# A change to a kernel

A Trainium2 kernel in raw Bass. Each change is traced through the code before it is run; then its result is given, and at the end why.

## The inputs

From the reference program:

~~~python
kernel_name = 'mk_xattn_ffn_d1_seqx_r2_4f4bd9'
~~~

The reference program's inputs, by name, type and shape:

~~~text
x: float32 [8, 512, 2048]
ctx_4096: float32 [8, 512, 2048]
L0_ffn_A_w: float32 [512, 2048]
L0_ffn_B_w: float32 [2048, 512]
L0_ffn_Wq_w: float32 [16, 2048]
L0_ffn_keys: float32 [64, 16]
~~~

## The kernel

This version passes the check below. Parts that the changes do not touch are left out, as marked.

~~~python
from contextlib import ExitStack
import numpy as np
import concourse.bass as bass
from concourse import mybir
F32 = mybir.dt.float32
F32R = mybir.dt.float32r
ALU = mybir.AluOpType
ACT = mybir.ActivationFunctionType
B, L, D = 8, 512, 2048
P = 128
CH = 512
GPB = D // CH
# ... lines 13 to 18 left out
NFFN, EXPERTS, RANK, RDIM, TOPE = 512, 64, 8, 16, 16
# ... lines 20 to 22 left out
KD = D // P
KN = NFFN // P
# ... lines 25 to 28 left out
def transform_tables():
# ... lines 30 to 64 left out
    for par in range(2):
        for fn in (cos, sin):
            for half in range(2):
# ... lines 68 to 75 left out
                elif half == 0:
# ... lines 77 to 104 left out
def build_program(nc, x, ctx, a_w, b_w, wq_w, keys, tables, out):
    with ExitStack() as st:
        place = [st]
        def sb(name, shape, dt=F32):
            return place[0].enter_context(nc.sbuf_tensor(name, shape, dt))
# ... lines 110 to 114 left out
        def sem(name):
            return st.enter_context(nc.semaphore(name))
        ident, pace = sb("ident", [P, P]), sb("pace", [P, 32])
        bn_x, norm_x = sb("bn_x", [P, LT, GPB, 6]), [sb(f"norm_x{n}", [P, LT, 2]) for n in range(2)]
        rstd2, shift2 = sb("rstd2", [P, TT]), sb("shift2", [P, TT])
        early = ExitStack()
        place[0] = early
        xfs, v_cyc, v_neg = [None, None], [None, None], [None, None]
        xfs[0], half_fold, stat_in = sb("xf0", [P, 4, CH]), sb("half_fold", [P, 4, CH]), sb("stat_in", [P, LT, CH])
        xfs[1], vf = sb("xf1", [P, 4, CH]), sb("vf", [P, 4, CH])
        fwd, v_last = sb("fwd", [P, 13, P]), sb("v_last", [P, CH])
        v_cyc[0], v_neg[0] = sb("v_cyc0", [P, 6, CH]), sb("v_neg0", [P, 6, CH])
        p_f, lags = sb("p_f", [P, 4, CH]), sb("lags", [P, 2, L])
        e, pick = sb("e", [P, CT, L]), sb("pick", [P, CT, L])
        v_neg[1], v_cyc[1] = sb("v_neg1", [P, 6, CH]), sb("v_cyc1", [P, 6, CH])
        w_hi, w_lo = sb("w_hi", [P, LT, CH], F32R), sb("w_lo", [P, LT, CH], F32R)
        wts_hi, wts_lo = sb("wts_hi", [P, 16, P], F32R), sb("wts_lo", [P, 16, P], F32R)
        prod = sb("prod", [P, 2, 4, CH])
        r_f, back = sb("r_f", [P, 8, CH]), sb("back", [P, 12, P])
        att_sb = sb("att_sb", [P, 4, CH])
        ones, rstd, shift = sb("ones", [P, 2]), sb("rstd", [P, LT]), sb("shift", [P, LT])
        consts = sb("consts", [P, 1 + LT])
        top, exp_top = sb("top", [P, CT, 16]), sb("exp_top", [P, CT, TOPK])
        neg_max, exp_sum, inv_sum = sb("neg_max", [P, CT]), sb("exp_sum", [P, CT]), sb("inv_sum", [P, CT])
        evac_ps = [ps(f"evac{s}", [P, CH]) for s in range(2)]
        lag_ps = [ps(f"lag{s}", [P, L]) for s in range(2)]
        pair_ps = ps("pair", [P, 4, CH])
        early.close()
        place[0] = st
        rows = [sb(f"rows{n}", [P, D]) for n in range(2)]
        xin, cin = sb("xin", [P, D // 2]), sb("cin", [P, D // 2])
# ... lines 146 to 153 stand in the diff
        score_exp, gate = sb("score_exp", [P, EXPERTS]), sb("gate", [P, EXPERTS])
        zg = sb("zg", [P, NFFN])
        zt_hi, zt_lo = sb("zt_hi", [P, KN, P], F32R), sb("zt_lo", [P, KN, P], F32R)
        b_in = under("b_in", [P, 4, KN, 512])
        b_lo, b_hi = sb("b_lo", [P, 4, KN, 512], F32R), sb("b_hi", [P, 4, KN, 512], F32R)
        tp_ps = [ps(f"tp{n}", [P, 4, P]) for n in range(2)]
        z_ps, sc_ps, zt_ps = ps("z", [P, NFFN]), ps("score_sums", [P, 512]), ps("zt", [P, KN, P])
        out_ps = [ps(f"out{n}", [P, 512]) for n in range(2)]
        start_loaded, tables_loaded, fwd_loaded, tables_split = (
            sem("start_loaded"), sem("tables_loaded"), sem("fwd_loaded"), sem("tables_split"))
        stat_loaded, stat_used = sem("stat_loaded"), sem("stat_used")
        norm_step, root_done, norm_ready = sem("norm_step"), sem("root_done"), sem("norm_ready")
        consts_set = sem("consts_set")
        x_loaded = [sem(f"x_loaded{n}") for n in range(2)]
        v_loaded, last_loaded, normed = sem("v_loaded"), sem("last_loaded"), sem("normed")
        x_half, x_ready, v_half, v_ready = sem("x_half"), sem("x_ready"), sem("v_half"), sem("v_ready")
        evac_ready, evac_act, evac_dve, minus_done = sem("evac_ready"), sem("evac_act"), sem("evac_dve"), sem("minus_done")
        dc_ready, dc_put = sem("dc_ready"), sem("dc_put")
        w_hi_done, w_lo_done = sem("w_hi_done"), sem("w_lo_done")
        pair_ready, prod_ready, add_done = sem("pair_ready"), sem("prod_ready"), sem("add_done")
        lag_ready, odd_copied, corr_summed = sem("lag_ready"), sem("odd_copied"), sem("corr_summed")
        topk_step, exp_done, inv_done, picked = sem("topk_step"), sem("exp_done"), sem("inv_done"), sem("picked")
        weighted, w_folded = sem("weighted"), sem("w_folded")
        even_copied, att_done, stored = sem("even_copied"), sem("att_done"), sem("stored")
        rows_loaded = [[sem(f"rows_loaded{n}_{h}") for h in range(2)] for n in range(RING)]
        small_loaded, xin_loaded, out_stored = sem("small_loaded"), sem("xin_loaded"), sem("out_stored")
        cin_loaded, c_added = sem("cin_loaded"), sem("c_added")
        part_loaded = [sem(f"part_loaded{n}") for n in range(PARTS)]
# ... lines 182 to 188 stand in the diff
        z_ready, zg_ready, zt_ready, zt_hi_done, zt_lo_done = (
            sem("z_ready"), sem("zg_ready"), sem("zt_ready"), sem("zt_hi_done"), sem("zt_lo_done"))
        out_ready, out_taken = sem("out_ready"), sem("out_taken")
        x_t = x.rearrange("b (j p) d -> b p j d", p=P)
        ctx_t = ctx.rearrange("b (j p) d -> b p j d", p=P)
        att_t = out.rearrange("b (j p) d -> b p j d", p=P)
        x_halves = x.rearrange("b l d -> (b l) d").rearrange("(h p) d -> h p d", p=P // 2)
        out_quarters, out_eighths = (out.rearrange("b l d -> (b l) d").rearrange("(h p) d -> h p d", p=P // n) for n in (4, 8))
        out_halves = out.rearrange("b l d -> (b l) d").rearrange("(h p) d -> h p d", p=P // 2)
        def at_tile(arr, t, pieces=2):
            return arr[bass.ds(pieces * t, pieces)].rearrange("h p d -> (h p) d")
        def quarter(r, off):
            return (3 + r + off) % GPB, (3 + r + off) // GPB
        def at_group(arr, k, r, off):
            q, later = quarter(r, off)
            return arr[bass.ds(k + later, 1), :, :, q * CH:(q + 1) * CH].rearrange("o p j c -> (o p) j c")
        def turned(l):
            return (evac_ps[0][:], pair_ps[:, 2, :], pair_ps[:, 3, :], evac_ps[1][:])[l]
        def left_in(t):
            return evac_ps[t][:] if t < 2 else lag_ps[t - 2][:]
        def is_step(i, n):
            return isinstance(i, int) and i == n
        def evac_cyc(i, n):
            return n if is_step(i, 0) else 12 * i - 4 + n
        def evac_neg(i, n):
            return 4 + n if is_step(i, 0) else 12 * i + n
        def evac_wt(i, n):
            return 12 * i + 4 + n - (8 if is_step(i, GROUPS) else 0)
# ... lines 217 to 220 left out
        def pair_out(i, n):
            return 8 * i + n - (2 if is_step(i, GROUPS) else 0)
        def prod_x(i, n):
            return n if is_step(i, 0) else 6 * i - 4 + n
        def prod_w(i, n):
            return 6 * i - 2 + n - (2 if is_step(i, GROUPS) else 0)
# ... lines 227 to 244 left out
        HALVES = (slice(0, D // 2), slice(D // 2, D))
# ... lines 246 to 249 left out
        def tp_at(t, q):
            return 4 * t + q
        def out_at(t, q):
            return 4 * t + q
        def later_tile(u):
            return not (isinstance(u, int) and u + 2 >= TT)
# ... lines 256 to 267 left out
        def _(sp):
# ... lines 269 to 292 left out
            def body(k, r, a, b, f, s):
                i = 4 * k + 3 + r
                if i + 2 < GROUPS:
                    sp.wait_ge(pair_ready, pair_x(i, 1) + 1)
# ... lines 297 to 332 left out
            def last_group(i):
                sp.wait_ge(stored, 16 * GPB)
                sp.wait_ge(pair_ready, pair_x(i - 1, 1) + 1)
                sp.wait_ge(stat_used, LT * (1 + GPB * (B - 1)))
                for h in range(2):
                    load_rows(0, 0, h)
                load_others(0, 0, 0)
                sp.wait_ge(v_ready, i + 1)
                for h in range(2):
                    load_rows(0, 1, h)
                sp.wait_ge(pair_ready, pair_x(i, 1) + 1)
                load_part(0)
                sp.wait_ge(evac_ready, evac_neg(i, 3) + 1)
                sp.wait_ge(dc_ready, i + 1)
                load_part(1)
                load_part(2)
                load_others(0, 0, 1)
                sp.wait_ge(prod_ready, prod_w(i, 3) + 1)
                sp.wait_ge(dc_put, i)
                load_part(3)
                load_others(0, 1, 0)
            def last_step(i):
                sp.wait_ge(evac_ready, evac_wt(i, 3) + 1)
                for h in range(2):
                    load_rows(0, 2, h)
                load_others(0, 1, 1)
                sp.wait_ge(prod_ready, prod_w(i, 1) + 1)
                for h in range(2):
                    load_rows(0, 3, h)
                sp.wait_ge(pair_ready, pair_w(i, 3) + 1)
# ... lines 363 to 370 stand in the diff
            steps(body)
            def tile_step(u, k, r, a, b, f):
                if later_tile(u) and not (isinstance(u, int) and u < 2):
                    sp.wait_ge(out_stored, 16 * (2 * u - 2))
                    load_rows(k, 3 + r, 1)
                if later_tile(u):
                    load_others(k, 3 + r, 1)
                if later_tile(u + 1):
                    load_others(k, 4 + r, 0)
                if is_step(u, 1):
                    sp.wait_ge(stored, 16 * GROUPS)
                if b:
                    store_half(u, r, 0)
                    if later_tile(u + 1):
                        sp.wait_ge(out_stored, 16 * (2 * u - 1))
                        load_rows(k, 4 + r, 0)
                    store_half(u, r, 1)
            each_tile(sp, tile_step)
            sp.wait_ge(out_stored, 2 * 16 * TT)
        @block.tensor
        def _(pe):
            def split_mm(out, lhs_hi, lhs_lo, rhs_hi, rhs_lo, start, stop):
                nc.tensor.matmul(out, lhs_hi, rhs_hi, start=start, stop=False)
                nc.tensor.matmul(out, lhs_hi, rhs_lo, start=False, stop=False)
                return nc.tensor.matmul(out, lhs_lo, rhs_hi, start=False, stop=stop)
            def turn_tile(t, q):
                if q == 0:
                    pe.wait_ge(xn_ready, t + 1)
# ... lines 399 to 407 stand in the diff
                def ctx_cyclic():
                    pe.wait_ge(v_ready, i + 1)
                    for n, fold in enumerate((0, 3, 2, 1)):
                        if n < 2:
                            if not is_step(i, 0):
                                pe.wait_ge(picked, CT * (i - 1) + n + 1)
                        else:
                            pe.wait_ge(evac_act, 6 * i + n - 1)
                        nc.tensor.matmul(evac_ps[n % 2][:], fwd[:, n, :], vf[:, fold, :], start=True, stop=True).then_inc(evac_ready, 1)
                def x_spectrum(n):
                    if n == 0:
                        pe.wait_ge(x_ready, i + 1)
                    if is_step(i, 1):
                        pe.wait_ge(prod_ready, prod_x(0, n) + 1)
                    elif not is_step(i, 0):
                        if n == 0:
                            pe.wait_ge(even_copied, i - 1)
                        else:
                            pe.wait_ge(att_done, i - 1)
                    for part, (t, fold) in enumerate(((4, 0), (1, 3)) if n == 0 else ((2, 2), (3, 1))):
                        last = nc.tensor.matmul(pair_ps[:, 2 * n + part, :], fwd[:, t, :], xfs[i % 2][:, fold, :], start=True, stop=True)
                    last.then_inc(pair_ready, 1)
                def ctx_negacyclic():
                    for n in range(4):
                        if n < 3:
                            pe.wait_ge(evac_act, 6 * i + 3 + n)
                        else:
                            pe.wait_ge(evac_dve, 2 * i + 1)
# ... lines 436 to 439 left out
                def turn_weights():
# ... lines 441 to 443 left out
                    for l in range(LT):
                        if l == 0 and a:
                            pe.wait_ge(evac_act, 6 * i + 6)
                        elif l == 1 and a:
                            pe.wait_ge(prod_ready, prod_x(i, 1) + 1)
                        elif l == 1:
                            pe.wait_ge(att_done, i - 1)
                        elif l == 3 and a:
                            pe.wait_ge(evac_dve, 2 * i + 2)
                        for t in range(CT):
                            last = nc.tensor.transpose(turned(l)[:, t * P:(t + 1) * P], pick[:, t, l * P:(l + 1) * P], ident[:])
                        last.then_inc(evac_ready, 1)
                def corr(tiles):
                    if is_step(i, 0):
                        pe.wait_ge(tables_loaded, 16 * 5)
                    pe.wait_ge(add_done, prod_x(i, 1) + 1)
                    for t in tiles:
                        if t >= 2:
                            pe.wait_ge(corr_summed, corr_at(i, t - 2, 1))
                        elif not is_step(i, 0):
                            pe.wait_ge(picked, CT * (i - 1) + 3 + t)
                        ch = slice(t * P, (t + 1) * P)
                        for part, cols in enumerate((slice(0, L // 2), slice(L // 2, L))):
                            for par in range(2):
                                last = nc.tensor.matmul(lag_ps[t % 2][:, cols], p_f[:, 2 * par + part, ch], lags[:, par, cols],
                                                        start=par == 0, stop=par == 1)
                        last.then_inc(lag_ready, 1)
                def weights_spectrum(n):
                    blk = W_BLOCKS[n]
                    if n >= 2:
                        pe.wait_ge(prod_ready, prod_w(i, n - 2) + 1)
                    elif a:
                        pe.wait_ge(prod_ready, prod_x(i, n) + 1)
                    elif n == 0:
# ... lines 478 to 483 left out
                    for part, first in sorted(enumerate((cos_in, sin_in)), key=lambda pf: pf[1]):
                        if n == 0:
                            pe.wait_ge(w_lo_done, LT * (i - 1) + first + 2)
                        for h in range(2):
                            t = 4 * blk + 2 * part + h
                            last = split_mm(pair_ps[:, 2 * (n % 2) + part, :], wts_hi[:, t, :], wts_lo[:, t, :],
                                            w_hi[:, first + h, :], w_lo[:, first + h, :], h == 0, h == 1)
                    last.then_inc(pair_ready, 1)
                def out_row(bank, n):
                    row = ((5, 7, 0), (4, 6, 1), (5, 7, 2), (4, 6, 3))[bank][n]
                    return nc.tensor.matmul(pair_ps[:, bank, :], back[:, 3 * bank + n, :], r_f[:, row, :], start=n == 0, stop=n == 2)
                if a:
                    ctx_cyclic()
                    x_spectrum(0)
                    x_spectrum(1)
                    ctx_negacyclic()
                if b:
                    turn_weights()
                if a:
                    corr((0, 1))
                if b:
                    for n in range(4):
                        weights_spectrum(n)
                if is_step(i, GROUPS):
                    turn_tile(0, 0)
                    turn_tile(0, 1)
                if a:
                    corr((2, 3))
                if b:
                    pe.wait_ge(prod_ready, prod_w(i, 2) + 1)
                    pe.wait_ge(add_done, prod_w(i, 1) + 1)
                    for bank in (0, 1):
                        out_row(bank, 0)
                        out_row(bank, 1)
                    pe.wait_ge(prod_ready, prod_w(i, 3) + 1)
                    for bank in (2, 3):
                        out_row(bank, 0)
# ... lines 521 to 550 stand in the diff
                    pe.wait_ge(zg_ready, u)
                    for m in range(KN):
# ... lines 553 to 566 stand in the diff
                def out_bank(q):
                    if is_step(u, 1) and q == 0:
                        pe.wait_ge(part_hi, PARTS)
                        pe.wait_ge(part_lo, PARTS)
                    if not (is_step(u, 1) and q < 2):
                        pe.wait_ge(out_taken, out_at(u - 1, q) - 1)
                    for m in range(KN):
                        last = split_mm(out_ps[q % 2][:], zt_hi[:, m, :], zt_lo[:, m, :],
                                        b_hi[:, q, m, :], b_lo[:, q, m, :], m == 0, m == KN - 1)
                    last.then_inc(out_ready, 1)
                if f:
                    turn_tile(u + 1, 0)
                    turn_tile(u + 1, 1)
                if b:
                    pe.wait_ge(zt_hi_done, u)
                    pe.wait_ge(zt_lo_done, u)
# ... lines 583 to 592 stand in the diff
            each_tile(pe, tile_step)
        @block.vector
        def _(dve):
            held = [0]
            def hold(sem_, value):
                dve.wait_ge(sem_, value)
                nc.vector.memset(pace[:, held[0] % 32:held[0] % 32 + 1], 0.0)
                held[0] += 1
            def statistics(src, q, n, tiles=range(LT)):
                for j in tiles:
                    op = nc.vector.bn_stats(bn_x[:, j, q, :], src[:, j, :])
                    if n is not None:
                        op.then_inc(stat_used, 1)
            def means(m):
                if not is_step(m, 0):
                    hold(norm_ready, NORM_OPS * m)
                for j in range(LT):
                    nc.vector.bn_aggr(norm_x[0][:, j, :], bn_x[:, j, :, :].rearrange("p g s -> p (g s)")).then_inc(norm_step, 1)
            def invert(m):
                dve.wait_ge(root_done, 3 * m + 3)
                nc.vector.reciprocal(norm_x[1][:, :, 1], norm_x[1][:, :, 1]).then_inc(norm_step, 1)
            dve.wait_ge(start_loaded, 16 * GPB)
            for q, buf in enumerate((e[:], pick[:], p_f[:], r_f[:, 4:8, :])):
                statistics(buf, q, None)
            nc.vector.memset(pace[:], 0.0).then_inc(stat_used, LT)
            hold(stat_used, LT)
            means(0)
            invert(0)
            mean2, root2, near2 = norm_x[0][:, 0, :], norm_x[1][:, 0, 0:1], norm_x[1][:, 0, 1:2]
            bn_x2 = bn_x[:, 0, :, :]
            def part_low(n):
                dve.wait_ge(part_hi, n + 1)
                nc.vector.tensor_tensor(part_of(n, a_lo, b_lo), part_of(n, a_in, b_in), part_of(n, a_hi, b_hi).bitcast(F32),
                                        ALU.subtract).then_inc(part_lo, 1)
            def tile_low(t, q):
                dve.wait_ge(tp_hi, tp_at(t, q) + 1)
                part = slice(4 * q, 4 * q + 4)
                nc.vector.tensor_tensor(xt[:, 1, part, :], tp_ps[q % 2][:], xt[:, 0, part, :].bitcast(F32),
                                        ALU.subtract).then_inc(tp_lo, 1)
            def half_statistics(t, slot, h):
                dve.wait_ge(x2_added, 2 * t + h + 1)
                for q in (2 * h, 2 * h + 1):
                    nc.vector.bn_stats(bn_x2[:, q, :], rows[slot][:, q * 512:(q + 1) * 512]).then_inc(stat2_step, 1)
            def tile_mean(t):
                hold(stat2_step, 9 * t + 4)
                nc.vector.bn_aggr(mean2, bn_x2.rearrange("p g s -> p (g s)")).then_inc(stat2_step, 1)
                dve.wait_ge(stat2_step, 9 * t + 5)
                nc.vector.tensor_scalar(root2, mean2[:, 1:2], EPS, None, ALU.add).then_inc(stat2_step, 1)
            def tile_normalizer(t):
                col = bass.ds(t, 1)
                dve.wait_ge(root2_done, t + 1)
                nc.vector.reciprocal(near2, near2).then_inc(stat2_step, 1)
                dve.wait_ge(stat2_step, 9 * t + 7)
                nc.vector.tensor_tensor(root2, root2, near2, ALU.mult).then_inc(stat2_step, 1)
                dve.wait_ge(stat2_step, 9 * t + 8)
                nc.vector.scalar_tensor_tensor(root2, root2, -0.5, near2, ALU.mult, ALU.mult).then_inc(stat2_step, 1)
                dve.wait_ge(stat2_step, 9 * t + 9)
                nc.vector.scalar_tensor_tensor(rstd2[:, col], root2, 1.5, near2, ALU.add, ALU.mult).then_inc(norm2_ready, 1)
                dve.wait_ge(norm2_ready, 2 * t + 1)
                nc.vector.scalar_tensor_tensor(shift2[:, col], mean2[:, 0:1], -1.0, rstd2[:, col],
                                               ALU.mult, ALU.mult).then_inc(norm2_ready, 1)
            def body(k, r, a, b, f, s):
                i = 4 * k + 3 + r
                cur, before = (r + 1) % 2, r % 2
                def products(idx, pair, vs, plus_one):
                    c_ps, s_ps = (pair_ps[:, 2 * pair + part, :].unsqueeze(1).broadcast_to((P, 2, CH)) for part in range(2))
                    slot = prod[:, pair, :, :]
                    if not (isinstance(idx, int) and idx < 2):
                        dve.wait_ge(add_done, idx - 1)
# ... lines 662 to 685 left out
                def topk(t, stage):
# ... lines 687 to 689 left out
                    elif stage == 1:
                        dve.wait_ge(topk_step, topk_at(i, t, 0))
                        op = nc.vector.tensor_scalar(neg_max[:, t:t + 1], top[:, t, 0:1], -1.0, None, ALU.mult)
                    elif stage == 2:
                        op = nc.vector.match_replace(pick[:, t, :], top[:, t, 0:8], e[:, t, :], NEG)
                    elif stage == 3:
                        hold(topk_step, topk_at(i, t, 2))
                        op = nc.vector.max(top[:, t, 8:16], pick[:, t, :])
                    elif stage == 4:
# ... lines 699 to 724 left out
                if a:
                    for n in range(2):
                        dve.wait_ge(pair_ready, pair_x(i, n) + 1)
# ... lines 728 to 763 left out
                if b:
                    for n in range(4):
                        blk = W_BLOCKS[n]
                        dve.wait_ge(pair_ready, pair_w(i, n) + 1)
# ... lines 768 to 773 left out
                        products(prod_w(i, n), n % 2, vs, blk < 2)
# ... lines 775 to 780 left out
                    tile_low(0, 1)
                    part_low(0)
                    tile_low(0, 2)
                    tile_low(0, 3)
                    part_low(1)
                    part_low(2)
                if a:
                    topk_stages((0, 1), range(6))
                    for t in (0, 1):
                        choose(t)
                    sums_of((2, 3))
                    topk_stages((2, 3), range(4))
                if is_step(i, GROUPS - 1):
                    choose_last()
                if b:
                    dve.wait_ge(even_copied, i)
                    dve.wait_ge(pair_ready, pair_out(i, 1) + 1)
                    nc.vector.tensor_tensor(att_sb[:, 0:2, :], att_sb[:, 2:4, :], pair_ps[:, 2:4, :], ALU.add)
                    nc.vector.tensor_tensor(att_sb[:, 2:4, :], att_sb[:, 2:4, :], pair_ps[:, 2:4, :], ALU.subtract).then_inc(att_done, 1)
                if a and not is_step(i, GROUPS - 1):
                    choose_last()
                if last_step:
                    part_low(3)
                    half_statistics(1, 1, 0)
                    half_statistics(1, 1, 1)
                    tile_mean(1)
                    tile_normalizer(1)
            steps(body)
# ... lines 809 to 815 stand in the diff
                    nc.vector.tensor_scalar(best_neg[:], best[:, 0:1], -1.0, None, ALU.mult).then_inc(route_step, 1)
                    nc.vector.match_replace(rest[:], best[:, 0:8], scores[:], NEG).then_inc(route_step, 1)
                    hold(route_step, 5 * u + 3)
                    nc.vector.max(best[:, 8:16], rest[:]).then_inc(route_step, 1)
                    hold(route_step, 5 * u + 4)
                    nc.vector.match_replace(rest[:], best[:, 8:16], rest[:], NEG).then_inc(route_step, 1)
                if b:
                    dve.wait_ge(zt_hi_done, u)
                    nc.vector.tensor_tensor(zt_lo[:], zt_ps[:], zt_hi[:].bitcast(F32), ALU.subtract).then_inc(zt_lo_done, 1)
                if a:
                    dve.wait_ge(gate_exp, 2 * u + 2)
                    nc.vector.reciprocal(gate_inv[:], gate_sum[:]).then_inc(gate_step, 1)
                    dve.wait_ge(gate_step, 2 * u + 1)
                    dve.wait_ge(route_step, 5 * u + 5)
                    nc.vector.tensor_scalar(gate[:], rest[:], NEG, gate_inv[:], ALU.is_equal, ALU.mult).then_inc(gate_step, 1)
                    dve.wait_ge(gate_step, 2 * u + 2)
                    nc.vector.tensor_tensor(gate[:], gate[:], score_exp[:], ALU.mult).then_inc(gate_ready, 1)
                if not b:
                    part_low(4)
                    part_low(5)
                if a:
                    dve.wait_ge(gate_ready, u + 1)
                    dve.wait_ge(z_ready, u + 1)
                    if b:
                        dve.wait_ge(zt_ready, u)
                    nc.vector.tensor_tensor(zg[:].rearrange("p (e r) -> p e r", r=RANK),
                                            z_ps[:].rearrange("p (e r) -> p e r", r=RANK),
                                            gate[:].unsqueeze(2).broadcast_to((P, EXPERTS, RANK)), ALU.mult).then_inc(zg_ready, 1)
# ... lines 844 to 864 left out
                    half_statistics(u + 2, (r + 3) % RING, 0)
                if later_tile(u):
                    half_statistics(u + 2, (r + 3) % RING, 1)
                    tile_mean(u + 2)
                add_out(2)
                add_out(3)
                if later_tile(u):
                    tile_normalizer(u + 2)
            each_tile(dve, tile_step)
        @block.scalar
        def _(act):
            def norm(k, r, off, tiles):
                for j in tiles:
                    t = slice(j, j + 1)
                    part = xfs[(3 + r + off) % 2][:, j, :]
                    nc.scalar.activation(part, part, ACT.Identity, bias=shift[:, t], scale=rstd[:, t]).then_inc(normed, 1)
            def norm_inputs(k, r, off):
                g = 4 * k + 3 + r + off
                act.wait_ge(x_loaded[g % 2], 16 * (g // 2 + 1))
                act.wait_ge(norm_ready, NORM_OPS * (k + quarter(r, off)[1]) + NORM_OPS)
            def root(m):
                mv, y = norm_x
                act.wait_ge(norm_step, NORM_STEPS * m + LT)
                nc.scalar.activation(y[:, :, 0], mv[:, :, 1], ACT.Identity, bias=consts[:, 0:1], scale=-0.5).then_inc(root_done, 1)
                nc.scalar.activation(mv[:, :, 0], mv[:, :, 0], ACT.Copy, scale=-1.0).then_inc(root_done, 1)
                act.wait_ge(root_done, 3 * m + 1)
                nc.scalar.activation(y[:, :, 1], y[:, :, 0], ACT.Sqrt, scale=-2.0).then_inc(root_done, 1)
            def part_high(n):
                act.wait_ge(part_loaded[n], 16)
                nc.scalar.activation(part_of(n, a_hi, b_hi), part_of(n, a_in, b_in), ACT.Copy).then_inc(part_hi, 1)
# ... lines 895 to 900 stand in the diff
            def norm_tile(t, slot):
                act.wait_ge(norm2_ready, 2 * t + 2)
                col = bass.ds(t, 1)
                nc.scalar.activation(xn[:], rows[slot][:], ACT.Identity, bias=shift2[:, col],
                                     scale=rstd2[:, col]).then_inc(xn_ready, 1)
            act.wait_ge(consts_set, 2)
            root(0)
            norm_inputs(-1, 1, 0)
            norm(-1, 1, 0, range(LT))
            def body(k, r, a, b, f, s):
                i = 4 * k + 3 + r
                cur, before = (r + 1) % 2, r % 2
                def evac_from(bank, n, dst):
                    act.wait_ge(evac_ready, n + 1)
                    nc.scalar.activation(dst, evac_ps[bank][:], ACT.Copy).then_inc(evac_act, 1)
                def minus(dst, src, n):
                    act.wait_ge(evac_act, n)
                    nc.scalar.activation(dst, src, ACT.Copy, scale=-1.0).then_inc(minus_done, 1)
                def weigh(g, t):
                    act.wait_ge(inv_done, CT * g + t + 1)
                    act.wait_ge(picked, CT * g + t + 1)
                    nc.scalar.activation(e[:, t, :], e[:, t, :], ACT.Copy, scale=inv_sum[:, t:t + 1]).then_inc(weighted, 1)
                def odd_copies(tiles):
                    for t in tiles:
                        act.wait_ge(lag_ready, CT * i + t + 1)
                        nc.scalar.activation(e[:, t, L // 2:L], lag_ps[t % 2][:, L // 2:L], ACT.Copy).then_inc(odd_copied, 1)
                def big_exp(g, t):
                    act.wait_ge(topk_step, topk_at(g, t, 2))
# ... lines 929 to 933 left out
                if a:
                    if b and not is_step(i, 1):
                        act.wait_ge(prod_ready, prod_w(i - 1, 3) + 1)
                    for part in range(2):
                        evac_from(part, evac_cyc(i, part), v_cyc[cur][:, part, :])
# ... lines 939 to 943 left out
                if a:
                    for part in range(2):
                        evac_from(part, evac_cyc(i, 2 + part), v_cyc[cur][:, 3 + part, :])
# ... lines 947 to 959 left out
                if is_step(i, 0):
                    act.wait_ge(tables_loaded, 16 * 5)
                    nc.scalar.activation(wts_hi[:].rearrange("p n m -> p (n m)"),
                                         r_f[:, 0:4, :].rearrange("p n c -> p (n c)"), ACT.Copy).then_inc(tables_split, 1)
                if b:
                    for l in range(LT):
                        act.wait_ge(evac_ready, evac_wt(i, l) + 1)
                        nc.scalar.activation(w_hi[:, l, :], turned(l), ACT.Copy).then_inc(w_hi_done, 1)
# ... lines 968 to 974 left out
                if is_step(i, GROUPS):
                    act.wait_ge(prod_ready, prod_w(i - 1, 3) + 1)
                    part_high(0)
                    part_high(1)
                    tile_root(0)
                    act.wait_ge(lag_ready, CT * GROUPS)
                    part_high(2)
                    act.wait_ge(prod_ready, prod_w(i, 1) + 1)
                    norm_tile(0, 0)
                    act.wait_ge(w_folded, 3 * CT * GROUPS)
                    part_high(3)
                if b:
                    act.wait_ge(add_done, prod_w(i, 2) + 1)
                    act.wait_ge(dc_ready, i)
                    nc.scalar.activation(r_f[0:1, 0, :], v_cyc[before][0:1, 0, :], ACT.Copy).then_inc(dc_put, 1)
                if a:
                    for t in (0, 1):
                        big_exp(i, t)
                    for t in (0, 1):
                        top_exp(i, t)
                    odd_copies((2, 3))
                    for t in (0, 1):
                        weigh(i, t)
                if is_step(i, GROUPS - 1):
                    for t in (2, 3):
                        big_exp(i, t)
                    for t in (2, 3):
                        top_exp(i, t)
                    for t in (2, 3):
                        weigh(i, t)
                if is_step(i, GROUPS):
                    act.wait_ge(prod_ready, prod_w(i, 3) + 1)
# ... lines 1007 to 1012 stand in the diff
                        act.wait_ge(stored, 16 * (i - 1))
# ... lines 1014 to 1027 stand in the diff
                if b:
                    act.wait_ge(zt_ready, u)
                    if not is_step(u, 1):
                        act.wait_ge(out_ready, out_at(u - 2, 3) + 1)
                    nc.scalar.activation(zt_hi[:], zt_ps[:], ACT.Copy).then_inc(zt_hi_done, 1)
                if a:
                    act.wait_ge(route_step, 5 * u + 3)
                    if b:
                        act.wait_ge(gate_ready, u)
                    nc.scalar.activation(score_exp[:], scores[:], ACT.Exp, bias=best_neg[:]).then_inc(gate_exp, 1)
                    act.wait_ge(route_step, 5 * u + 4)
                    nc.scalar.activation(best_exp[:], best[:], ACT.Exp, bias=best_neg[:], accum_out=gate_sum[:]).then_inc(gate_exp, 1)
                if not b:
                    act.wait_ge(pair_ready, pair_out(GROUPS, 1) + 1)
                    part_high(4)
                    part_high(5)
                if f:
                    for q in range(4):
# ... lines 1046 to 1051 stand in the diff
                    part_high(7)
                if later_tile(u):
                    tile_root(u + 2)
            each_tile(act, tile_step)
        @block.gpsimd
        def _(pool):
            def begin_fold_x(g):
                xf = xfs[g % 2]
                pool.wait_ge(normed, LT * g + LT)
                if g == 1:
                    pool.wait_ge(x_ready, 1)
                else:
                    pool.wait_ge(v_ready, max(g, 1))
                nc.gpsimd.tensor_tensor(half_fold[:, 0:2, :], xf[:, 0:4:2, :], xf[:, 1:4:2, :], ALU.add)
                nc.gpsimd.tensor_tensor(half_fold[:, 2:4, :], xf[:, 0:4:2, :], xf[:, 1:4:2, :], ALU.subtract).then_inc(x_half, 1)
            def end_fold_x(g):
                xf = xfs[g % 2]
                pool.wait_ge(x_half, g + 1)
                nc.gpsimd.tensor_tensor(xf[:, 0:2, :], half_fold[:, 0:4:2, :], half_fold[:, 1:4:2, :], ALU.add)
                nc.gpsimd.tensor_tensor(xf[:, 2:4, :], half_fold[:, 0:4:2, :], half_fold[:, 1:4:2, :], ALU.subtract).then_inc(x_ready, 1)
            def begin_fold_v(g):
                pool.wait_ge(v_loaded, 16 * g + 16)
                if not is_step(g, 0):
                    pool.wait_ge(x_ready, g + 1)
                nc.gpsimd.tensor_tensor(half_fold[:, 0:2, :], vf[:, 0:4:2, :], vf[:, 1:4:2, :], ALU.add)
            def end_fold_v(g):
                nc.gpsimd.tensor_tensor(half_fold[:, 2:4, :], vf[:, 0:4:2, :], vf[:, 1:4:2, :], ALU.subtract).then_inc(v_half, 1)
                pool.wait_ge(v_half, g + 1)
                nc.gpsimd.tensor_tensor(vf[:, 0:2, :], half_fold[:, 0:4:2, :], half_fold[:, 1:4:2, :], ALU.add)
                nc.gpsimd.tensor_tensor(vf[:, 2:4, :], half_fold[:, 0:4:2, :], half_fold[:, 1:4:2, :], ALU.subtract).then_inc(v_ready, 1)
            def add_products(idx, slot, dst):
                pool.wait_ge(prod_ready, idx + 1)
                nc.gpsimd.tensor_tensor(dst, prod[:, slot, 0:2, :], prod[:, slot, 2:4, :], ALU.add).then_inc(add_done, 1)
# ... lines 1085 to 1124 left out
            def body(k, r, a, b, f, s):
# ... lines 1126 to 1148 left out
                if b:
                    if not is_step(i, 1):
                        pool.wait_ge(pair_ready, pair_out(i - 1, 1) + 1)
                    for n in range(4):
                        blk = W_BLOCKS[n]
                        add_products(prod_w(i, n), n % 2, r_f[:, 2 * blk:2 * blk + 2, :])
# ... lines 1155 to 1170 left out
def laid_out(name, a):
    if name in _INS[:2]:
        return a[:, ROWS, :]
    if name == "L0_ffn_A_w":
        return a.reshape(NFFN, 4, 4, P).transpose(1, 3, 2, 0).reshape(4, P, D)
    if name == "L0_ffn_B_w":
        return a.reshape(4, 512, KN, P).transpose(0, 3, 2, 1).reshape(4, P, D)
    if name == "L0_ffn_Wq_w":
        wide = np.zeros((P, KD, 32), a.dtype)
        wide[:, :, :RDIM] = a.reshape(RDIM, KD, P).transpose(2, 1, 0)
        return wide.reshape(P, KD * 32)
    tall = np.zeros((4, 32, EXPERTS), a.dtype)
    tall[:, :RDIM] = a.T
    return tall.reshape(P, EXPERTS)
def kernel(**inputs):
# ... lines 1186 to 1198 left out
    out = nc.dram_tensor("out_0_dram", (B, L, D), _mybir.dt.float32, kind="ExternalOutput").ap()
# ... lines 1200 to 1202 left out
~~~

## The check

Each version is built for the chip and then run in the instruction-level simulator with its race detector on. The run must end, and the outputs must be finite and agree with the reference within bounds. A version can fail by a data race, a semaphore race, a deadlock, NaN or inf, wrong values, a read of memory that it has not written, or a refusal by the build. The simulator fills memory that was never written with NaN and refuses most reads of bytes that still belong to an earlier tile.

## Change 1, to the kernel above

~~~diff
--- before.py
+++ after.py
@@ -146,8 +146,8 @@
         a_in = under("a_in", [P, KD, NFFN])
         a_lo, a_hi = sb("a_lo", [P, KD, NFFN], F32R), sb("a_hi", [P, KD, NFFN], F32R)
         rows += [sb(f"rows{n}", [P, D]) for n in range(2, RING)]
-        xn, xt = sb("xn", [P, D]), sb("xt", [P, 2, KD, P], F32R)
-        wq, keys4, q_sb = sb("wq", [P, KD, 32]), sb("keys4", [P, EXPERTS]), sb("q_sb", [P, 2, P])
+        xn, xt, xt_full = sb("xn", [P, D]), sb("xt", [P, 2, KD, P], F32R), sb("xt_full", [P, 2, 4, P])
+        wq, keys4, q_sb = sb("wq", [P, KD, 32]), sb("keys4", [P, EXPERTS]), sb("q_sb", [P, P])
         best, best_neg, best_exp = sb("best", [P, TOPE]), sb("best_neg", [P, 1]), sb("best_exp", [P, TOPE])
         gate_sum, gate_inv = sb("gate_sum", [P, 1]), sb("gate_inv", [P, 1])
         scores, rest = sb("scores", [P, EXPERTS]), sb("rest", [P, EXPERTS])
@@ -182,7 +182,8 @@
         part_hi, part_lo = sem("part_hi"), sem("part_lo")
         x2_added, stat2_step, root2_done, norm2_ready = (
             sem("x2_added"), sem("stat2_step"), sem("root2_done"), sem("norm2_ready"))
-        xn_ready, tp_ready, tp_hi, tp_lo = sem("xn_ready"), sem("tp_ready"), sem("tp_hi"), sem("tp_lo")
+        xn_ready, tp_ready = sem("xn_ready"), sem("tp_ready")
+        tp_hi, tp_lo, tp_full = sem("tp_hi"), sem("tp_lo"), sem("tp_full")
         q_ready, q_copied, sc_ready, sc_copied = sem("q_ready"), sem("q_copied"), sem("sc_ready"), sem("sc_copied")
         route_step, gate_exp, gate_step, gate_ready = (
             sem("route_step"), sem("gate_exp"), sem("gate_step"), sem("gate_ready"))
@@ -363,8 +364,8 @@
                 sp.dma_start(wq[:].rearrange("p m r -> p (m r)"), wq_w).then_inc(small_loaded, 16)
                 sp.dma_start(keys4[:], keys).then_inc(small_loaded, 16)
                 load_part(4)
+                sp.wait_ge(add_done, prod_w(i, 3) + 1)
                 load_part(5)
-                sp.wait_ge(add_done, prod_w(i, 3) + 1)
                 load_part(6)
                 load_part(7)
                 load_others(0, 2, 0)
@@ -399,9 +400,22 @@
                 n = tp_at(t, q)
                 if not (isinstance(n, int) and n < 2):
                     pe.wait_ge(tp_lo, n - 1)
+                    pe.wait_ge(tp_full, n - 1)
                 for m in range(4):
                     last = nc.tensor.transpose(tp_ps[q % 2][:, m, :], xn[:, (4 * q + m) * P:(4 * q + m + 1) * P], ident[:])
                 last.then_inc(tp_ready, 1)
+            def queries(t, q):
+                if is_step(t, 0):
+                    if q == 0:
+                        pe.wait_ge(small_loaded, 32)
+                elif q == 0:
+                    pe.wait_ge(sc_copied, t)
+                    pe.wait_ge(q_copied, t)
+                pe.wait_ge(tp_full, tp_at(t, q) + 1)
+                for j in range(4):
+                    last = nc.tensor.matmul(sc_ps[32 * j:32 * j + 32, 0:P], wq[:, 4 * q + j, :], xt_full[:, q % 2, j, :],
+                                            start=q == 0, stop=q == 3)
+                last.then_inc(q_ready, 1)
             pe.wait_ge(fwd_loaded, 16)
             def body(k, r, a, b, f, s):
                 i = 4 * k + 3 + r
@@ -521,30 +535,22 @@
                         out_row(bank, 1)
                     if is_step(i, GROUPS):
                         turn_tile(0, 2)
+                        queries(0, 0)
                     pe.wait_ge(add_done, prod_w(i, 2) + 1)
                     pe.wait_ge(dc_put, i)
                     out_row(0, 2)
                     out_row(1, 2).then_inc(pair_ready, 1)
                     if is_step(i, GROUPS):
                         turn_tile(0, 3)
+                        queries(0, 1)
                     pe.wait_ge(add_done, prod_w(i, 3) + 1)
                     out_row(2, 2)
                     out_row(3, 2).then_inc(pair_ready, 1)
             steps(body)
             def tile_step(u, k, r, a, b, f):
                 if a:
-                    pe.wait_ge(tp_hi, tp_at(u, 3) + 1)
-                    pe.wait_ge(tp_lo, tp_at(u, 3) + 1)
-                    if is_step(u, 0):
-                        pe.wait_ge(small_loaded, 32)
-                    else:
-                        pe.wait_ge(sc_copied, u)
-                    for g in range(KD // 4):
-                        for j in range(4):
-                            kt = 4 * g + j
-                            last = nc.tensor.matmul(sc_ps[32 * j:32 * j + 32, 0:2 * P], wq[:, kt, :], xt[:, :, kt, :].bitcast(F32),
-                                                    start=g == 0, stop=g == KD // 4 - 1)
-                    last.then_inc(q_ready, 1)
+                    queries(u, 2)
+                    queries(u, 3)
                 if b:
                     if is_step(u, 1):
                         pe.wait_ge(att_done, GROUPS)
@@ -553,14 +559,15 @@
                         last = nc.tensor.transpose(zt_ps[:, m, :], zg[:, m * P:(m + 1) * P], ident[:])
                     last.then_inc(zt_ready, 1)
                 if a:
+                    pe.wait_ge(tp_hi, tp_at(u, 3) + 1)
+                    pe.wait_ge(tp_lo, tp_at(u, 3) + 1)
                     for kt in range(KD):
                         if is_step(u, 0) and kt % 4 == 0:
                             pe.wait_ge(part_hi, kt // 4 + 1)
                             pe.wait_ge(part_lo, kt // 4 + 1)
                         if kt == 4:
                             pe.wait_ge(q_copied, u + 1)
-                            nc.tensor.matmul(sc_ps[:, 2 * P:2 * P + EXPERTS], q_sb[:, 0, :], keys4[:], start=True, stop=False)
-                            nc.tensor.matmul(sc_ps[:, 2 * P:2 * P + EXPERTS], q_sb[:, 1, :], keys4[:], start=False, stop=True).then_inc(sc_ready, 1)
+                            nc.tensor.matmul(sc_ps[:, P:P + EXPERTS], q_sb[:], keys4[:], start=True, stop=True).then_inc(sc_ready, 1)
                         last = split_mm(z_ps[:], xt[:, 0, kt, :], xt[:, 1, kt, :], a_hi[:, kt, :], a_lo[:, kt, :],
                                         kt == 0, kt == KD - 1)
                     last.then_inc(z_ready, 1)
@@ -583,10 +590,12 @@
                     out_bank(0)
                 if f:
                     turn_tile(u + 1, 2)
+                    queries(u + 1, 0)
                 if b:
                     out_bank(1)
                 if f:
                     turn_tile(u + 1, 3)
+                    queries(u + 1, 1)
                 if b:
                     out_bank(2)
                     out_bank(3)
@@ -809,7 +818,7 @@
             def tile_step(u, k, r, a, b, f):
                 if a:
                     dve.wait_ge(sc_ready, u + 1)
-                    nc.vector.tensor_copy(scores[:], sc_ps[:, 2 * P:2 * P + EXPERTS]).then_inc(sc_copied, 1)
+                    nc.vector.tensor_copy(scores[:], sc_ps[:, P:P + EXPERTS]).then_inc(sc_copied, 1)
                     hold(sc_copied, u + 1)
                     nc.vector.max(best[:, 0:8], scores[:]).then_inc(route_step, 1)
                     dve.wait_ge(route_step, 5 * u + 1)
@@ -895,6 +904,11 @@
             def tile_high(t, q):
                 act.wait_ge(tp_ready, tp_at(t, q) + 1)
                 nc.scalar.activation(xt[:, 0, 4 * q:4 * q + 4, :], tp_ps[q % 2][:], ACT.Copy).then_inc(tp_hi, 1)
+            def tile_full(t, q):
+                n = tp_at(t, q)
+                if not (isinstance(n, int) and n < 2):
+                    act.wait_ge(q_ready, n - 1)
+                nc.scalar.activation(xt_full[:, q % 2, :, :], tp_ps[q % 2][:], ACT.Copy).then_inc(tp_full, 1)
             def tile_root(t):
                 act.wait_ge(stat2_step, 9 * t + 6)
                 nc.scalar.activation(norm_x[1][:, 0, 1:2], norm_x[1][:, 0, 0:1], ACT.Sqrt).then_inc(root2_done, 1)
@@ -1007,6 +1021,7 @@
                     act.wait_ge(dc_put, i)
                     for q in range(3):
                         tile_high(0, q)
+                        tile_full(0, q)
                 if b:
                     act.wait_ge(pair_ready, pair_out(i, 0) + 1)
                     if not is_step(i, 1):
@@ -1014,14 +1029,15 @@
                     nc.scalar.activation(att_sb[:, 2:4, :], pair_ps[:, 0:2, :], ACT.Copy).then_inc(even_copied, 1)
                 if is_step(i, GROUPS):
                     tile_high(0, 3)
+                    tile_full(0, 3)
                     tile_root(1)
             steps(body)
             def tile_step(u, k, r, a, b, f):
                 if a:
-                    act.wait_ge(q_ready, u + 1)
+                    act.wait_ge(q_ready, 4 * u + 4)
                     if b:
                         act.wait_ge(sc_ready, u)
-                    nc.scalar.activation(q_sb[:].rearrange("p s t -> p (s t)"), sc_ps[:, 0:2 * P], ACT.Copy).then_inc(q_copied, 1)
+                    nc.scalar.activation(q_sb[:], sc_ps[:, 0:P], ACT.Copy).then_inc(q_copied, 1)
                 if f and a:
                     act.wait_ge(tp_ready, tp_at(u, 3) + 1)
                     norm_tile(u + 1, (r + 2) % RING)
@@ -1046,6 +1062,7 @@
                         if q == 0 and a:
                             act.wait_ge(z_ready, u + 1)
                         tile_high(u + 1, q)
+                        tile_full(u + 1, q)
                 if not b:
                     act.wait_ge(stored, 16 * GROUPS)
                     part_high(6)
~~~

### Trace

1. Hunks in order.
 - Allocation: adds `xt_full` (4096 bytes a partition) and cuts `q_sb` from 1024 to 512, so everything after `xt` in SBUF moves.
 - Semaphores: adds `tp_full`.
 - Sync queue: moves `add_done` wait `prod_w(i, 3) + 1` ahead of `load_part(5)`.
 - PE: `turn_tile` also waits `tp_full`; new `queries` accumulates into `sc_ps[.., 0:P]`, spread over steps.
 - PE tile step: the old query loop goes; the `tp_hi`/`tp_lo` waits move before the z loop; one score matmul into columns P onward.
 - PE: `queries(u + 1, 0)` and `(u + 1, 1)` after the turns.
 - DVE: `scores` is read from new columns.
 - ACT: `tile_full` added and called after each `tile_high`; `q_copied` copy waits `4 * u + 4`.

2. Space. The late area starts after ident 512, pace 128, bn_x 384, norm_x 64, rstd2 and shift2 128 each (TT = 32): 1344 bytes. RING is taken as 4 from the four rows loaded. Late bytes: rows0/1 16384, xin and cin 8192, a_lo and a_hi 65536, rows2/3 16384, xn 8192, xt 16384, xt_full 4096, wq 2048, keys4 256, q_sb 512, best and best_exp 128, three scalars up to 96, four score buffers 1024, zg 2048, zt 4096, b_lo and b_hi 65536. The sum is 210912, with the base 212256. The Trainium skill gives about 208 KiB usable. It fits by about 600 bytes.

3. Accumulation in `sc_ps`. For tile u+1, q=0 has start, q=3 has stop. Between them no score matmul occurs: score u is issued at `kt == 4` of step u, before `queries(u + 1, 0)`; score u+1 follows `queries(u + 1, 3)`. Each j writes its own 32-partition quadrant. Starts therefore do not clear a live sum. `q == 0` waits `sc_copied, t` and `q_copied, t`, so the readers of tile t-1 are finished with the bank. This closes.

4. Could the new handshake lock? Last step: turns (0,0), (0,1); ACT does high and full 0 and 1; turn (0,2) waits `tp_full` 1; `queries(0,0)` waits `tp_full` 1 and `small_loaded` 32, whose loads follow the wait for `pair_w(i, 3)`. `tile_full(0,2)` waits `q_ready` 1, which `queries(0,0)` gives. Turn (0,3) waits `tp_full` 2; `queries(0,1)` brings `q_ready` 2; `tile_full(0,3)` waits 2. In step 0, queries 2 and 3 bring 4, which is the ACT wait `4 * 0 + 4`. A middle tile, u=5: `tile_full(6,0)` has n=24, waits `q_ready` 23, met once `queries(5,2)` completes. No cycle is found.

5. `xt_full` first bytes. Early offsets: w_hi is [127488,135680), and `xt_full` is [131072,135168) relative to the same base. The first writer, `tile_full(0,0)`, follows ACT's wait `prod_ready, prod_w(i, 3) + 1`, which follows `pair_w(i, 3)`, the last use of w_hi. Who writes before the first read? `queries` waits `tp_full, tp_at(t, q) + 1`. Closed.

6. Does DVE's read of `tp_ps` meet the new ACT read? `tile_high(t, q)` increments `tp_hi`; DVE's `tile_low` waits `tp_hi, tp_at(t, q) + 1` and reads `tp_ps[q % 2][:]`. ACT's next instruction, `tile_full(t, q)`, reads that same bank and all its partitions. For q=0 of tile 0 its only guard is none; for q=2, `q_ready` 1, which says nothing about DVE's `tile_low(0, 2)`. No wait puts `tile_low` before or after `tile_full`. The Trainium skill's PSUM page says ScalarE and VectorE on one bank and quadrant at once raise `PSUM_COLLISION`, reads against reads included. Before the change, the ACT read had finished through `tp_hi` before DVE began. This is an unordered bank access on every tile.

7. The moved loads. `under` is left out, but `b_in` sharing b_lo's start is consistent with `part_low` writing b_lo from `b_in` and with the waits of the old loads. The new b_lo starts at about 145376, 8192 bytes a part:
 - part 4: [145376,153568)
 - part 5: [153568,161760)
 - part 6: [161760,169952)
 - part 7: [169952,178144)
 
 Early: wts_hi from 143872, wts_lo [152064,160256), prod [160256,176640), r_f [176640,193024). Part 5 now touches prod, and the moved `add_done` wait covers that.

8. Part 7 formerly ended near 174560, inside prod. It now reaches r_f row 0 by about 1504 bytes. Who still uses that row? PE `out_row(0, 2)` takes row 0 of `(5, 7, 0)`; ACT writes `r_f[0:1, 0, :]` and increments `dc_put`. The sync queue waits only `add_done, prod_w(i, 3) + 1` before `load_part(5)`, then issues 6 and 7. That orders pool's additions and the prod reads, but not ACT's last `dc_put` write (the earlier `dc_put` wait in `last_group` reaches only 31) nor PE's read. PE is held longer now: `turn_tile(0, 2)` and `queries(0, 0)` stand before `out_row(0, 2)`. A wait on `pair_out` is absent from these printed sync lines. The body of `load_part` is left out; its callers carry all the visible waits. So a DMA write to r_f and PE's read of it are unordered.

9. b_hi parts: b_hi starts near 178144. Parts 4 and 5 cover r_f and back, behind ACT's `pair_out(GROUPS, 1)` wait; parts 6 and 7 cover back's tail and att_sb, behind `stored, 16 * GROUPS`. Those close.

10. Weighing: the arithmetic and handshakes hold, while two accesses lack order. The r_f overlap with part 7 is a write against a read and a write with nothing between; the ACT and DVE reads of one tp bank are a second case. Both point to unordered access to the same memory, expected to be flagged before any wrong value reaches the comparison.

Verdict before the run: it fails with a data race (chance of passing: 8 in 100).

### Result

The version failed with a data race.

~~~text
PsumBankConflict: PSUM bank conflict (core 0): DVE READ(tp0) and the earlier Activation READ(tp0) both use PSUM bank 0, partitions 0-31, and nothing orders them: the earlier instruction is Activation instruction #1184 and engine DVE is only synchronized with Activation instructions through #1183.
Prior Instruction I-15515 : ACT Activation out=[dt.float32@xt_full_set:[[1024, 128], [1, 512]]] in=[dt.float32@tp0_set:[[512, 128], [1, 512]], 0, 1, 0] func=ActivationFunctionType.Copy  update:S[tp_full]++1
Current Instruction I-12002 : DVE TensorTensor wait:S[tp_hi]>=1 out=[dt.float32r@xt_set+2048:[[4096, 128], [1, 512]]] in=[dt.float32@tp0_set:[[512, 128], [1, 512]], dt.float32@xt_set:[[4096, 128], [1, 512]]] op=AluOpType.subtract  update:S[tp_lo]++1
~~~

## Trying a fix

Step 6 found this: DVE I-12002 is `tile_low`, held only by `tp_hi` at 1, which covers Activation #1183; the later reader I-15515, #1184, is `tile_full` on tp0. `tile_low` must also wait for `tp_full`. Step 8's unordered write, part 7 over r_f row 0, is mended too.

~~~diff
--- before.py
+++ after.py
@@ -368,4 +368,5 @@
                 load_part(5)
                 load_part(6)
+                sp.wait_ge(pair_ready, pair_out(i, 0) + 1)
                 load_part(7)
                 load_others(0, 2, 0)
@@ -636,4 +637,5 @@
             def tile_low(t, q):
                 dve.wait_ge(tp_hi, tp_at(t, q) + 1)
+                dve.wait_ge(tp_full, tp_at(t, q) + 1)
                 part = slice(4 * q, 4 * q + 4)
                 nc.vector.tensor_tensor(xt[:, 1, part, :], tp_ps[q % 2][:], xt[:, 0, part, :].bitcast(F32),
~~~

Every `tile_low` now follows both ACT reads of its bank. `tile_full` needs only earlier queries, whose turns need older `tp_lo` counts, so no cycle appears. Part 7 now follows `out_row(0, 2)` and, through it, the `dc_put` write; the small loads that `queries(0, 0)` needs are issued before this wait. Space is unchanged. The risk lies in left-out lines: the DVE order around `add_out`, and early readers of the bank that `sc_ps` takes over. Chance of passing: 77 in 100.

The patched version passed the check.

The run confirms that `tile_low` behind `tp_full` cures the fault; the patched version was not run on a chip. It gives up DVE's start ahead of `tile_full`. The part 7 wait was not tested alone, and its overlap is inferred from the left-out `under`, `part_of` and `load_part`. The argument against a cycle leaves out that those `queries` at `q == 0` also wait for `sc_copied` and `q_copied`, or `small_loaded`. `turn_tile`'s own `tp_full` wait now repeats what `tp_lo` gives.

## Why change 1 failed

Two engines may not touch one PSUM bank and quadrant unordered, reads against reads included. That rule is the PSUM page's in the Trainium skill. In the earlier passing kernel `tile_high` was ACT's only read of the bank for a turn; its next read followed a new turn, which waited for `tp_lo`. A chip would be harmed when the reads overlap: the page measures wrong data for ScalarE and VectorE reads.

The trace in hindsight. Step 6 decided the case and holds. Its "on every tile" relies on left-out calls of `tile_low`; the message shows tile 0 only. Steps 7 and 8 rest on the left-out `under`, `part_of` and `load_part`; granted those, the overlap with row 0 is 1504 bytes. That second fault is likely, but no run reported it: the first run stopped at the PSUM pair, and the patched version already orders part 7 after `out_row(0, 2)`. Space (step 2) is settled: the program was built and ran, and the patch allocates nothing more.

To carry over. When a second read of a PSUM bank is added behind one that signals another engine, check that the new read and the other engine's access are ordered, since two reads also collide: either the other engine's wait covers the new read, or the new read waits for the other engine. When a new buffer shifts later ones, check each shifted load against the waits set for its old bytes.
